# A change to a kernel

A Trainium2 kernel in raw Bass. Each change is traced through the code before it is run; then its result is given, and at the end why.

## The inputs

From the reference program:

~~~python
kernel_name = 'mk_conv_preact_d2_conv_nchw256_718ce3'
~~~

The reference program's inputs, by name, type and shape:

~~~text
x: float32 [4, 256, 64, 64]
L0_conv_w_off: float32 [27, 256, 3, 3]
L0_conv_b_off: float32 [27]
L0_conv_w_conv: float32 [256, 256, 3, 3]
L1_conv_w1: float32 [256, 256, 3, 3]
L1_conv_gamma1: float32 [256]
L1_conv_beta1: float32 [256]
L1_conv_w2: float32 [256, 256, 3, 3]
L1_conv_gamma2: float32 [256]
L1_conv_beta2: float32 [256]
~~~

## The kernel

This version passes the check below. Parts that the changes do not touch are left out, as marked.

~~~python
def build(nc, x, w_off, b_off, w_conv, w1, w2, bn_params, ident, group_avg, sel_hl, base, out):
    import concourse.bass as bass
    from concourse import mybir
    from contextlib import ExitStack
    F32, F32R, BF16, I32 = mybir.dt.float32, mybir.dt.float32r, mybir.dt.bfloat16, mybir.dt.int32
    ALU, ACT, AX = mybir.AluOpType, mybir.ActivationFunctionType, mybir.AxisListType
    ds = bass.ds
    NB, C, H, W = 4, 256, 64, 64
    CT = C // 128
    TAPS = 9
    RC = 8
    PX = RC * W
    NR = H // RC
    NCH = NB * NR
    PT = PX // 128
    NG = TAPS * PT
    RING = 12
    QP = 65
    NW = CT * TAPS * C
    EPS = 1e-5
    tbl = [nc.dram_tensor(f"quads{b}", (QP, QP, 4, C), F32).ap() for b in range(NB)]
    x1_d = nc.dram_tensor("x1", (NB, C, H, W), F32).ap()
    h1_d = nc.dram_tensor("h1", (NB, C, H, W), F32).ap()
    def rows_of(t, b, r0, n):
        v = t.rearrange("b (t c) h w -> b c t h w", c=128)
        return v[ds(b, 1), :, :, ds(r0, n), :].rearrange("b c t h w -> (b c) t (h w)")
    def flat(ap):
        return ap.rearrange("p t h w -> p t (h w)")
# ... lines 29 to 32 left out
    def need(eng, s, v):
        if not isinstance(v, int) or v > 0:
            eng.wait_ge(s, v)
    s_held = sem("held")
    def hold(eng, s, v):
        if isinstance(v, int) and v <= 0:
            return
        eng.wait_ge(s, v)
        eng.sem_inc(s_held, 1)
# ... lines 42 to 45 left out
    with outer, names:
# ... lines 47 to 50 left out
        class Chunk:
            def __init__(self, b, r, r_half, p, first, last):
                self.b, self.r, self.p, self.first, self.last = b, r, p, first, last
                self.n, self.half = b * NR + r, b * (NR // 2) + r_half
# ... lines 55 to 68 stand in the diff
            ST = sb(one, "ST", [128, 3, CT, PX])
            wconv = sb(one, "wconv", [128, CT, TAPS, C])
            woff = sb(one, "woff", [128, CT, TAPS, 64], F32R)
            xo = sb(one, "xo", [128, 2, CT, 10, W])
            xf = sb(one, "xf", [128, 2, CT, 10, W])
            po = sb(one, "po", [128, 2, 2, CT, 10, W + 2], F32R)
            pf = sb(one, "pf", [128, 2, 2, CT, 10, W + 2], F32R)
            yT = sb(one, "yT", [128, PT, C])
            om_c = sb(one, "om_c", [64, PX])
            om = sb(one, "om", [128, PT, 27])
            base_s = sb(one, "base_s", [128, NR, PT * 18])
            pos = sb(one, "pos", [128, 3, PT * 18])
            posi = sb(one, "posi", [128, PT * 18], I32)
            mk = sb(one, "mk", [128, 3, PT * TAPS])
            quad = sb(one, "quad", [128, NR, NG], I32)
            wts = sb(one, "wts", [128, NR, 4 * NG])
# ... lines 85 to 89 left out
            idn = sb(one, "idn", [128, 128])
            gavg = sb(one, "gavg", [128, 128])
# ... lines 92 to 95 left out
            st0 = sb(one, "st0", [128, CT, NR, 6])
            st1 = sb(one, "st1", [128, CT, NR, 6])
            mv = sb(one, "mv", [128, CT, 2])
            gm = sb(one, "gm", [128, CT, 2])
            gsq = sb(one, "gsq", [128, CT])
            sc0 = sb(one, "sc0", [128, CT])
            bi0 = sb(one, "bi0", [128, CT])
            sc1 = sb(one, "sc1", [128, CT])
            bi1 = sb(one, "bi1", [128, CT])
# ... lines 105 to 108 left out
            psX = ps(one, "psX", [128, 512])
            psT = ps(one, "psT", [128, CT, PX])
# ... lines 111 to 117 stand in the diff
            raw_off = ST[:, 0, :, :].rearrange("p t x -> p (t x)")[:, 0:CT * TAPS * 27].rearrange(
                "p (t k j) -> p t k j", t=CT, k=TAPS)
            zero_sb = xf[:, 0, :, :, :].rearrange("p t h w -> p (t h w)")[:, 0:2 * C]
# ... lines 121 to 123 left out
            z_stat = sem("z_stats_done")
# ... lines 125 to 127 left out
            s_gnst, s_gnmm, s_gnv, s_gnsq, s_gnok = sem("gn_moments"), sem("gn_group_sums"), sem("gn_var"), sem("gn_sqrt"), sem("gn_ready")
            s_gch, s_gsum = sem("gn_step"), sem("gn_aggregated")
            CREDIT = 2
            o_load = [sem(f"o_x_loaded{i}") for i in range(2)]
            o_y, o_hi, o_split, o_conv = sem("o_y_ready"), sem("o_hi_ready"), sem("o_split_ready"), sem("o_conv_done")
            o_tr, o_yt, o_tw = sem("o_y_transposed"), sem("o_yT_ready"), sem("o_table_written")
# ... lines 134 to 137 left out
            d_xl = [sem(f"d_xres_loaded{i}") for i in range(2)]
            d_x1, d_stat, d_store = sem("d_x1_ready"), sem("d_stats_done"), sem("d_x1_stored")
# ... lines 140 to 152 stand in the diff
            @block.sync
            def _(sp):
                for dst, src in ((idn[:], ident), (gavg[:], group_avg), (selhl[:], sel_hl),
# ... lines 156 to 158 left out
                    sp.dma_start(dst, src).then_inc(s_const, 16)
                sp.wait_ge(s_zero, 2)
                sp.dma_start(boff[0:27, :], b_off.rearrange("(a o) -> a o", o=1)).then_inc(s_const, 16)
                sp.sem_inc(f_store, CREDIT)
                sp.wait_ge(z_stat, CREDIT)
                def load_z(z):
                    hold(sp, z_stat, z.n - 1 + CREDIT)
                    sp.dma_start(xz[:, z.p], rows_of(x, z.b, z.r * RC, RC)).then_inc(z_load[z.p], 16)
                def one_time_loads():
                    sp.dma_start(stage, w1.rearrange("(t c) k o -> c t (k o)", c=128)).then_inc(s_wraw, 16)
                    sp.dma_start(wconv[:].rearrange("p t k o -> p t (k o)"),
                                 w_conv.rearrange("(t c) k o -> c t (k o)", c=128)).then_inc(s_wconv, 16)
                    table_border()
                def table_border():
                    sp.wait_ge(s_zero, 6)
                    rows = [tbl[b][y, :, 2 * q:2 * q + 2, :].rearrange("x q c -> x (q c)") for b in range(NB) for y, q in ((0, 0), (QP - 1, 1))]
                    cols = [tbl[b][:, xx, q, :] for b in range(NB) for xx, q in ((0, 0), (0, 2), (QP - 1, 1), (QP - 1, 3))]
                    for d in rows:
                        sp.dma_start(d, zero_sb[0:QP, 0:d.shape[1]]).then_inc(s_edge, 16)
                    sp.wait_ge(s_edge, 16 * len(rows))
                    for d in cols:
                        sp.dma_start(d, zero_sb[0:QP, 0:d.shape[1]]).then_inc(s_edge, 16)
                def store_x1(b, r, n):
                    hold(sp, d_x1, n + 1 + CREDIT)
                    sp.dma_start(rows_of(x1_d, b, r * RC, RC), x1c[:]).then_inc(d_store, 16)
                def load_f(f):
# ... lines 185 to 205 stand in the diff
                        if s == 1:
                            sp.wait_ge(s_edge, 16 * 6 * NB)
                        store_x1(s - 1, NR - 1, f.n + NR - 1)
                        hold(sp, d_store, 16 * (f.n + NR))
# ... lines 210 to 215 stand in the diff
                            for dy in range(2):
                                for dx in range(2):
                                    dst = tbl[o.b][ds(o.r * RC + h + 1 - dy, PT, step=2), 1 - dx:1 - dx + W, 2 * dy + dx, :]
                                    sp.dma_start(dst.rearrange("t x c -> x t c"),
                                                 yT[64 * h:64 * h + 64, :, :]).then_inc(o_tw, 16)
# ... lines 221 to 227 stand in the diff
            def _(pool):
                pool.memset(ones[:], 1.0).then_inc(s_zero, 1)
                pool.memset(boff[:], 0.0).then_inc(s_zero, 1)
                pool.memset(xf[:], 0.0).then_inc(s_zero, 1)
                pool.memset(po[:].bitcast(F32), 0.0).then_inc(s_zero, 1)
                pool.memset(pf[:].bitcast(F32), 0.0).then_inc(s_zero, 1)
                pool.memset(eps_t[:], EPS).then_inc(s_zero, 1)
                def emit(s, z, o, d, f):
                    if not d:
                        return
                    if d.first:
                        if s == 0:
                            pool.wait_ge(s_tern, 1)
                            pool.wait_ge(s_edge, 16 * 6 * NB)
                        hold(pool, o_tw, 128 * (d.n + NR))
                    hold(pool, o_idx, d.n + 1)
                    hold(pool, d_tr, TAPS * (d.n - 1) + CREDIT)
                    pool.tensor_copy(quad_c[:, d.p, :], quad[:, ds(d.r, 1), :].rearrange("p r i -> p (r i)")).then_inc(d_qpick, 1)
                    hold(pool, d_qpick, d.n + 1)
                    for i in range(NG):
                        if i % PT == RING % PT:
                            hold(pool, d_tr, TAPS * d.n + (i - RING) // PT + 1 + CREDIT)
                        pool.indirect_dma_start(
                            out=G[:, i % RING, :], out_offset=None, in_=tbl[d.b].rearrange("y x q c -> (y x) (q c)"),
                            in_offset=bass.IndirectOffsetOnAxis(ap=quad_c[:, d.p, i:i + 1], axis=0)).then_inc(d_g[i % RING], 16)
                schedule(pool, emit)
            @block.scalar
            def _(act):
# ... lines 256 to 258 left out
                def group_sqrt(norm):
                    act.wait_ge(s_gnv, NORMS.index(norm) + 1)
                    act.activation(gsq[:], gsq[:], ACT.Sqrt, bias=eps_t[:, 0:1]).then_inc(s_gnsq, 1)
                def om_evac(o):
                    act.wait_ge(o_conv, o.n + 1 + CREDIT)
                    act.activation(om_c[:], psA[0:64, :], ACT.Identity, bias=boff[:, 0:1], scale=1.0).then_inc(o_omc, 1)
                def om_turned(o):
                    act.wait_ge(o_om, o.n + 1)
                    need(act, o_idx, o.n)
# ... lines 268 to 277 stand in the diff
                            for t in range(PT):
                                i = PT * k + t
                                act.wait_ge(d_g[i % RING], 16 * (NG // RING * d.n + i // RING + 1))
                                g = G[:, i % RING, 0:C]
# ... lines 282 to 312 stand in the diff
                            act.wait_ge(f_stat, f.n + CREDIT)
# ... lines 314 to 331 stand in the diff
                def step(ins):
                    ins.then_inc(s_init, 1)
                    count[0] += 1
                    dve.wait_ge(s_init, count[0])
                for free in (f_split, o_split, d_x1, d_mac, z_stat, f_stat):
                    dve.sem_inc(free, CREDIT)
                dve.wait_ge(s_const, 112)
                dve.wait_ge(s_zero, 6)
                step(dve.memset(woff[:].bitcast(F32), 0.0))
                step(dve.tensor_copy(woff[:, :, :, 0:27], raw_off))
# ... lines 342 to 348 stand in the diff
                    step(dve.tensor_reduce(wst[:, 2:3], raw, AX.X, ALU.min))
                    dve.tensor_scalar(wst[:, 2:3], wst[:, 2:3], -1.0, None, ALU.mult).then_inc(s_wtr, 1)
                    dve.wait_ge(s_wrd, 2 * m + 1)
                    step(dve.tensor_reduce(wmm[:, 0:1], ps_w_row, AX.X, ALU.max))
                    dve.tensor_scalar(wmm[:, 1:3], idn[0:2, 0:2], wmm[:, 0:1], None, ALU.mult).then_inc(s_wtr, 1)
                    dve.wait_ge(s_wrd, 2 * m + 2)
                    step(dve.tensor_copy(wall[:, 0:3], ps_w[:, 0:3]))
                    step(dve.tensor_scalar(wall[:, 3:4], wall[:, 0:1], 1.0 / (C * C * TAPS), None, ALU.mult))
                    step(dve.tensor_tensor(wall[:, 1:2], wall[:, 1:2], wall[:, 3:4], ALU.subtract))
                    step(dve.scalar_tensor_tensor(wall[:, 2:3], wall[:, 2:3], -1.0, wall[:, 3:4], ALU.mult, ALU.subtract))
                    step(dve.tensor_tensor(wall[:, 4:5], wall[:, 1:2], wall[:, 2:3], ALU.subtract))
# ... lines 360 to 371 stand in the diff
                    ins.then_inc(s_gsum, 1)
                    dve.wait_ge(s_gsum, c + 1)
                    mean, var = mv[:, :, 0], mv[:, :, 1]
# ... lines 375 to 388 stand in the diff
                    dve.scalar_tensor_tensor(bias, gm[:, :, 0], -1.0, scale, ALU.mult, ALU.mult).then_inc(s_gnok, 1)
                def split(c, src, pad, y, hi, done, conv):
                    dve.wait_ge(y, c.n + 1)
                    dve.wait_ge(conv, c.n - 1 + CREDIT)
                    rows = slice(c.top, c.top + c.rows)
                    for t in range(CT):
                        i = dve.tensor_copy(pad[:, c.p, 0, t, rows, 1:W + 1], src[:, c.p, t, rows, :])
                    i.then_inc(hi, 1)
                    if c.first or c.last:
                        edge = 0 if c.first else 9
                        for part in range(2):
                            dve.memset(pad[:, c.p, part, :, edge, 1:W + 1].bitcast(F32), 0.0)
                    dve.wait_ge(hi, c.n + 1)
                    for t in range(CT):
                        i = dve.tensor_tensor(pad[:, c.p, 1, t, rows, 1:W + 1], src[:, c.p, t, rows, :],
                                              pad[:, c.p, 0, t, rows, 1:W + 1].bitcast(F32), ALU.subtract)
                    i.then_inc(done, 1)
                def finish_deform(b, r, n, p, half):
                    dve.wait_ge(d_conv, TAPS * (n + 1))
                    dve.wait_ge(d_xl[p], 16 * (half + 1))
                    need(dve, d_store, 16 * n)
                    dve.tensor_tensor(x1c[:], psD[:], xres[:, p], ALU.add).then_inc(d_x1, 1)
                    need(dve, d_x1, n + 1 + CREDIT)
                    for t in range(CT):
                        i = dve.bn_stats(st1[:, t, ds(r, 1), :].rearrange("p r s -> p (r s)"), x1c[:, t, :])
                    i.then_inc(d_stat, 1)
                def take_stats(z):
                    dve.wait_ge(z_load[z.p], 16 * (z.half + 1))
                    for t in range(CT):
                        i = dve.bn_stats(st0[:, t, ds(z.r, 1), :].rearrange("p r s -> p (r s)"), xz[:, z.p, t, :])
                    i.then_inc(z_stat, 1)
                def indices(o):
# ... lines 421 to 426 left out
                    v3 = lambda a: a.rearrange("p (t i) -> p t i", t=PT)
                    yx = lambda a, m: a.rearrange("p (t k m) -> p k t m", t=PT, m=2)[:, :, :, m]
                    kt = lambda a: a.rearrange("p (k t) -> p k t", t=PT)
# ... lines 430 to 440 left out
                    m9 = mk[:, 0, :].rearrange("p (t k) -> p k t", t=PT)
# ... lines 442 to 446 left out
                    go(dve.scalar_tensor_tensor(kt(mk[:, 1, :]), yx(Fl, 0), float(QP), yx(Fl, 1), ALU.mult, ALU.add))
# ... lines 448 to 454 stand in the diff
                        dve.tensor_copy(wts_c[:, d.p, :], wts[:, ds(d.r, 1), :].rearrange("p r i -> p (r i)")).then_inc(d_pick, 1)
                        dve.wait_ge(d_pick, d.n + 1)
                    for k in range(TAPS):
                        if d:
                            for q in range(1, 4):
                                for t in range(PT):
                                    i = PT * k + t
                                    g = G[:, i % RING, :]
                                    if q == 1:
                                        dve.wait_ge(d_m0, NG * d.n + i + 1 + CREDIT)
                                    else:
                                        dve.wait_ge(d_mac, 3 * NG * d.n + 3 * PT * k + PT * (q - 2) + t + 1 + CREDIT)
                                    dve.scalar_tensor_tensor(g[:, 0:C], g[:, q * C:(q + 1) * C], wts_c[:, d.p, q * NG + i:q * NG + i + 1],
                                                             g[:, 0:C], ALU.mult, ALU.add).then_inc(d_mac, 1)
                            if k == 0 and not d.first:
                                finish_deform(d.b, d.r - 1, d.n - 1, 1 - d.p, d.half if d.p else d.half - 1)
# ... lines 471 to 501 stand in the diff
            def _(pe):
                pe.wait_ge(s_zero, 6)
                pe.wait_ge(s_const, 112)
                def weight_extremes(m):
                    pe.wait_ge(s_wtr, 2 * m + 1)
                    pe.transpose(ps_w_row, wst[:, 1:3], idn[:]).then_inc(s_wrd, 1)
# ... lines 508 to 517 stand in the diff
                        for t in range(CT):
                            for part in range(2):
                                ins = pe.matmul(acc[:, oc, :].rearrange("p (h w) -> p h w", h=RC), w[:, t, tap, oc * m:(oc + 1) * m],
                                                pad[:, c.p, part, t, dy:dy + RC, dx:dx + W],
                                                start=(first and t == 0 and part == 0), stop=(last and t == CT - 1 and part == 1))
                    return ins
                def deform_tap(d, k):
                    pe.wait_ge(d_st, TAPS * d.n + k + 1)
                    if k == 0:
                        need(pe, d_x1, d.n + CREDIT)
                    for oc in range(CT):
                        for t in range(CT):
                            ins = pe.matmul(psD[:, oc, :], wconv[:, t, k, oc * 128:(oc + 1) * 128], ST[:, k % 3, t, :],
                                            start=(k == 0 and t == 0), stop=(k == TAPS - 1 and t == CT - 1))
# ... lines 532 to 538 stand in the diff
                def emit(s, z, o, d, f):
                    if s == -1 and o.first:
                        pe.wait_ge(s_woff, 1)
                    if s == 0 and d.first:
# ... lines 543 to 549 stand in the diff
                            for t in range(PT):
                                for c in range(CT):
                                    ins = pe.transpose(psT[:, c, t * 128:(t + 1) * 128],
                                                       G[:, (PT * k + t) % RING, c * 128:(c + 1) * 128], idn[:])
# ... lines 554 to 556 left out
                        if o:
                            for tap in O_TAPS.get(k, []):
                                if tap == 0:
                                    pe.wait_ge(o_split, o.n + 1 + CREDIT)
                                    need(pe, o_omc, o.n)
# ... lines 562 to 579 stand in the diff
                                    pe.wait_ge(f_split, f.n + 1 + CREDIT)
                                    pe.wait_ge(f_h, f.n + CREDIT)
                                ins = conv_tap(f, pf, qw, psF, tap, tap == 0, tap == TAPS - 1, 128)
                                if tap == TAPS - 1:
                                    ins.then_inc(f_conv, 1)
                    if d:
                        deform_tap(d, TAPS - 1)
                    if s == -1 and o.first:
# ... lines 588 to 597 stand in the diff
        two = ExitStack()
        names2 = ExitStack()
        with two, names2:
# ... lines 601 to 622 left out
            def batches(eng, emit):
                with eng.Fori(0, NB) as b:
                    walk(eng, lambda r, rh, p, first, last: emit(Chunk(b, r, rh, p, first, last)))
            block2 = two.enter_context(nc.Block())
            @block2.sync
            def _(sp):
                def emit(c):
                    hold(sp, g_split, c.n - 1 + CR)
                    sp.dma_start(flat(xg[:, c.p, :, c.top:c.top + c.rows, :]), rows_of(h1_d, c.b, c.y0, c.rows)).then_inc(g_load[c.p], 16)
                batches(sp, emit)
                hold(sp, g_conv, NCH + CR)
                def load_four(j):
                    for u in range(4):
                        b, r = j // 2, 4 * (j % 2) + u
                        hold(sp, e_st[u], 16 * j)
                        sp.dma_start(work[:, u, :].rearrange("p (t x) -> p t x", t=CT), rows_of(h1_d, b, r * RC, RC)).then_inc(e_lh[u], 16)
                        hold(sp, e_sum, 4 * j + u - 1 + CR)
                        sp.dma_start(work[:, 4 + u % 2, :].rearrange("p (t x) -> p t x", t=CT), rows_of(x1_d, b, r * RC, RC)).then_inc(e_lx[u % 2], 16)
                load_four(0)
                with sp.Fori(1, NCH // 4) as j:
                    load_four(j)
            @block2.gpsimd
            def _(pool):
                pool.memset(pg[:].bitcast(F32), 0.0).then_inc(g_zero, 1)
                def emit(c):
                    hold(pool, g_hi, c.n + 1)
                    rows = slice(c.top, c.top + c.rows)
                    if c.first or c.last:
                        edge = 0 if c.first else 9
                        for t in range(CT):
                            pool.memset(pg[:, c.p, 1, t, edge, 1:W + 1].bitcast(F32), 0.0)
                            pool.memset(pg[:, c.p, 0, t, edge, 1:W + 1].bitcast(F32), 0.0)
                    for t in range(CT):
                        i = pool.tensor_tensor(pg[:, c.p, 1, t, rows, 1:W + 1], xg[:, c.p, t, rows, :],
                                               pg[:, c.p, 0, t, rows, 1:W + 1].bitcast(F32), ALU.subtract)
                    i.then_inc(g_split, 1)
                pool.sem_inc(g_split, CR)
                batches(pool, emit)
                with pool.Fori(0, NCH // 4) as j:
                    for u in range(4):
                        hold(pool, e_sum, 4 * j + u + 1 + CR)
                        pool.dma_start(rows_of(out, j // 2, (4 * (j % 2) + u) * RC, RC),
                                       work[:, u, :].rearrange("p (t x) -> p t x", t=CT)).then_inc(e_st[u], 16)
                for u in range(4):
                    hold(pool, e_st[u], 16 * (NCH // 4))
            @block2.scalar
            def _(act):
                act.wait_ge(g_ag, 1)
                act.activation(sq[:], sq[:], ACT.Sqrt, bias=eps_t[:, 0:1]).then_inc(g_sq, 1)
                act.wait_ge(g_bn, 1)
                act.wait_ge(g_zero, 1)
                def emit(c):
                    act.wait_ge(g_load[c.p], 16 * (c.half + 1))
                    act.wait_ge(g_conv, c.n - 1 + CR)
                    rows = slice(c.top, c.top + c.rows)
                    for t in range(CT):
                        act.activation(pg[:, c.p, 0, t, rows, 1:W + 1], xg[:, c.p, t, rows, :], ACT.Relu,
                                       bias=bias_b[:, 0, t:t + 1], scale=scale_b[:, 0, t:t + 1])
                    for t in range(CT):
                        i = act.activation(xg[:, c.p, t, rows, :], xg[:, c.p, t, rows, :], ACT.Relu,
                                           bias=bias_b[:, 0, t:t + 1], scale=scale_b[:, 0, t:t + 1])
                    i.then_inc(g_hi, 1)
                batches(act, emit)
                act.wait_ge(g_ag, 2)
                act.activation(sq[:], sq[:], ACT.Sqrt, bias=eps_t[:, 0:1]).then_inc(g_sq, 1)
                act.wait_ge(g_bn, 2)
                with act.Fori(0, NCH // 4) as j:
                    def relu1(u):
                        act.wait_ge(e_lh[u], 16 * (j + 1))
                        for t in range(CT):
                            v = work[:, u, t * PX:(t + 1) * PX]
                            i = act.activation(v, v, ACT.Relu, bias=bias_b[:, 0, t:t + 1], scale=scale_b[:, 0, t:t + 1])
                        i.then_inc(e_r1, 1)
                    def relu2(u):
                        act.wait_ge(e_mac, 4 * j + u + 1)
                        for t in range(CT):
                            v = work[:, u, t * PX:(t + 1) * PX]
                            i = act.activation(v, v, ACT.Relu, bias=bias_b[:, 1, t:t + 1], scale=1.0)
# ... lines 701 to 707 left out
            def _(dve):
# ... lines 709 to 723 left out
                def emit(c):
                    dve.wait_ge(g_conv, c.n + 1 + CR)
                    dst = h2[:, :, ds(c.n * PX, PX)]
                    dve.tensor_copy(dst, psG[:, c.p]).then_inc(g_h, 1)
                    for t in range(CT):
                        i = dve.bn_stats(bn2_stats[:, t, ds(c.n, 1), :].rearrange("p r s -> p (r s)"), psG[:, c.p, t, :])
                    i.then_inc(g_stat, 1)
# ... lines 731 to 753 left out
            def _(pe):
                def emit(c):
                    pe.wait_ge(g_split, c.n + 1 + CR)
                    pe.wait_ge(g_stat, c.n - 1 + CR)
                    for tap in range(TAPS):
                        dy, dx = tap // 3, tap % 3
                        for oc in range(CT):
                            for t in range(CT):
                                for part in range(2):
                                    i = pe.matmul(psG[:, c.p, oc, :].rearrange("p (h w) -> p h w", h=RC), qw[:, t, tap, oc * 128:(oc + 1) * 128],
                                                  pg[:, c.p, part, t, dy:dy + RC, dx:dx + W],
                                                  start=(tap == 0 and t == 0 and part == 0),
                                                  stop=(tap == TAPS - 1 and t == CT - 1 and part == 1))
                    i.then_inc(g_conv, 1)
# ... lines 768 to 797 left out
~~~

## The check

Each version is built for the chip and then run in the instruction-level simulator with its race detector on. The run must end, and the outputs must be finite and agree with the reference within bounds. A version can fail by a data race, a semaphore race, a deadlock, NaN or inf, wrong values, a read of memory that it has not written, or a refusal by the build. The simulator fills memory that was never written with NaN and refuses most reads of bytes that still belong to an earlier tile. The race detector takes semaphore waits and drains, with what follows from them, as order. Queue order serves between TensorE's matmuls and transposes, except in the row-tile case below; on another engine it does not order a compute instruction's write after an earlier compute instruction's read, whatever the distance. It also counts as data races, when nothing orders them, two engines on one PSUM bank and 32-partition quadrant, reads included; two matmuls from different row tiles of one tiling mode into one bank and quadrant; and two Pool instructions in which different Q7 cores both read or both write the same 16 partitions, the cores being counted from each operand's start partition. A wait on an engine's compute instruction covers its earlier compute instructions. Most reads of SBUF or PSUM bytes last written under another tensor's name are refused, padding included.

## Change 1, to the kernel above

~~~diff
--- before.py
+++ after.py
@@ -55,14 +55,16 @@
                 self.top = 1 if first else 0
                 self.rows = 10 - (1 if first else 0) - (1 if last else 0)
                 self.y0 = r * RC - (0 if first else 1)
-            def before(self):
-                return Chunk(self.b, self.r - 1, self.half - self.b * (NR // 2) - (1 - self.p), 1 - self.p, False, False)
-        def walk(eng, emit):
+            def after(self):
+                return Chunk(self.b, self.r + 1, self.half - self.b * (NR // 2) + self.p, 1 - self.p, False,
+                             isinstance(self.r, int) and self.r + 1 == NR - 1)
+        def walk(eng, emit, peeled=1):
             emit(0, 0, 0, True, False)
-            with eng.Fori(0, NR // 2 - 1) as j:
+            with eng.Fori(0, (NR - 1 - peeled) // 2) as j:
                 emit(2 * j + 1, j, 1, False, False)
                 emit(2 * j + 2, j + 1, 0, False, False)
-            emit(NR - 1, NR // 2 - 1, 1, False, True)
+            for r in range(NR - peeled, NR):
+                emit(r, r // 2, r % 2, False, r == NR - 1)
         one = ExitStack()
         with one:
             G = sb(one, "G", [128, RING, 4 * C])
@@ -111,7 +113,8 @@
             psD = ps(one, "psD", [128, CT, PX])
             psF = ps(one, "psF", [128, CT, PX])
             ps_yT, ps_om = psX[:, 0:C], psX[:, 256:256 + PT * 27]
-            ps_gn = psF[:, 0, 0:2 * CT]
+            ps_gn0 = psX[:, 384:384 + 2 * CT]
+            ps_gn1 = psF[:, 0, 0:2 * CT]
             ps_w_row, ps_w = psD[0:2, 0, 0:128], psD[:, 1, 0:8]
             stage = G[:, 0:5, :].rearrange("p s c -> p (s c)")[:, 0:NW]
             tmpq = G[:, 5:10, :].rearrange("p s c -> p (s c)")[:, 0:NW]
@@ -140,13 +143,21 @@
             f_load = [sem(f"f_x1_loaded{i}") for i in range(2)]
             f_y, f_hi, f_split, f_conv = sem("f_y_ready"), sem("f_hi_ready"), sem("f_split_ready"), sem("f_conv_done")
             f_h, f_stat, f_store = sem("f_h1_ready"), sem("f_stats_done"), sem("f_h1_stored")
-            def schedule(eng, emit):
+            def schedule(eng, emit, ahead=False):
                 for s in range(-2, NB + 1):
                     def at(r, rh, p, first, last):
-                        emit(s, *(Chunk(b, r, rh, p, first, last) if 0 <= b < NB else None for b in (s + 2, s + 1, s, s - 1)))
-                    walk(eng, at)
-            O_TAPS = {1: [0, 1], 2: [2, 3], 3: [4], 4: [5, 6], 5: [7], 6: [8]}
-            F_TAPS = {2: [0], 3: [1, 2], 4: [3], 5: [4, 5], 6: [6], 7: [7, 8]}
+                        now = [Chunk(b, r, rh, p, first, last) if 0 <= b < NB else None for b in (s + 2, s + 1, s, s - 1)]
+                        if not ahead:
+                            return emit(s, *now)
+                        if last:
+                            then = (Chunk(s + 2, 0, 0, 0, True, False) if 0 <= s + 2 < NB else None, None)
+                        else:
+                            then = (now[1] and now[1].after(), now[3] and now[3].after())
+                        emit(s, *now, *then)
+                    walk(eng, at, 3 if ahead else 1)
+            O_TAPS = {0: [0, 1], 1: [2, 3], 2: [4, 5], 3: [6, 7], 4: [8]}
+            F_TAPS = {0: [0], 1: [1], 2: [2], 3: [3], 4: [4], 5: [5], 6: [6], 7: [7, 8]}
+            F_TAPS_FIRST = {3: [0, 1], 4: [2, 3], 5: [4, 5], 6: [6], 7: [7, 8]}
             NORMS = [(0, 0), (0, 1), (0, 2), (1, 0), (0, 3), (1, 1), (1, 2), (1, 3)]
             IXS = 13
             block = one.enter_context(nc.Block())
@@ -185,21 +196,19 @@
                     hold(sp, f_split, f.n - 1 + CREDIT)
                     sp.dma_start(flat(xf[:, f.p, :, f.top:f.top + f.rows, :]),
                                  rows_of(x1_d, f.b, f.y0, f.rows)).then_inc(f_load[f.p], 16)
-                def emit(s, z, o, d, f):
-                    if o:
-                        if s == -1 and o.first:
-                            one_time_loads()
-                        hold(sp, o_split, o.n - 1 + CREDIT)
-                        hold(sp, o_tr, PT * (o.n - 1) + CREDIT)
-                        sp.dma_start(flat(xo[:, o.p, :, o.top:o.top + o.rows, :]),
-                                     rows_of(x, o.b, o.y0, o.rows)).then_inc(o_load[o.p], 16)
-                    if f and not f.first:
-                        load_f(f)
+                def load_o(o):
+                    hold(sp, o_split, o.n - 1 + CREDIT)
+                    hold(sp, o_tr, PT * (o.n - 1) + CREDIT)
+                    sp.dma_start(flat(xo[:, o.p, :, o.top:o.top + o.rows, :]),
+                                 rows_of(x, o.b, o.y0, o.rows)).then_inc(o_load[o.p], 16)
+                def emit(s, z, o, d, f, o2, f2):
                     if d:
                         hold(sp, d_x1, d.n - 1 + CREDIT)
                         sp.dma_start(xres[:, d.p], rows_of(x, d.b, d.r * RC, RC)).then_inc(d_xl[d.p], 16)
                     if z:
                         load_z(z)
+                    if s == -1 and o.first:
+                        one_time_loads()
                     if d and not d.first:
                         store_x1(d.b, d.r - 1, d.n - 1)
                     if f and f.first:
@@ -210,6 +219,10 @@
                         load_f(f)
                         if s == NB:
                             sp.dma_start(stage, w2.rearrange("(t c) k o -> c t (k o)", c=128)).then_inc(s_wraw, 16)
+                    if f2:
+                        load_f(f2)
+                    if o2:
+                        load_o(o2)
                     if o:
                         hold(sp, o_yt, PT * (o.n + 1))
                         for h in range(2):
@@ -221,7 +234,7 @@
                     if f:
                         hold(sp, f_h, f.n + 1 + CREDIT)
                         sp.dma_start(rows_of(h1_d, f.b, f.r * RC, RC), h1c[:]).then_inc(f_store, 16)
-                schedule(sp, emit)
+                schedule(sp, emit, ahead=True)
                 hold(sp, f_store, 16 * NCH + CREDIT)
                 hold(sp, d_store, 16 * NCH)
             @block.gpsimd
@@ -268,10 +281,20 @@
                     act.activation(om[:].rearrange("p t j -> p (t j)"), ps_om, ACT.Copy).then_inc(o_sig, 1)
                     act.activation(mk[:, 0, :].rearrange("p (t k) -> p t k", t=PT),
                                    ps_om.rearrange("p (t j) -> p t j", t=PT)[:, :, 18:27], ACT.Sigmoid).then_inc(o_sig, 1)
-                def emit(s, z, o, d, f):
+                def normalise(c, src, load, scale, bias, ready, norm):
+                    hold(act, load[c.p], 16 * (c.half + 1))
+                    if c.first:
+                        act.wait_ge(s_gnok, NORMS.index(norm) + 1)
+                    for t in range(CT):
+                        v = src[:, c.p, t, c.top:c.top + c.rows, :]
+                        i = act.activation(v, v, ACT.Identity, bias=bias[:, t:t + 1], scale=scale[:, t:t + 1])
+                    i.then_inc(ready, 1)
+                def emit(s, z, o, d, f, o2, f2):
                     for k in range(TAPS):
                         if f and f.first and k == 1:
                             group_sqrt((1, f.b))
+                        if z and z.last and k == 5:
+                            group_sqrt((0, z.b))
                         if d:
                             if k == 0:
                                 act.wait_ge(d_pick, d.n + 1)
@@ -282,31 +305,23 @@
                                 act.activation(g, g, ACT.Copy, scale=wts_c[:, d.p, i:i + 1]).then_inc(d_m0, 1)
                             if k > 0:
                                 st_evac(d, k - 1)
-                        if o and k == 0:
-                            hold(act, o_load[o.p], 16 * (o.half + 1))
-                            if o.first:
-                                act.wait_ge(s_gnok, NORMS.index((0, o.b)) + 1)
-                            for t in range(CT):
-                                v = xo[:, o.p, t, o.top:o.top + o.rows, :]
-                                i = act.activation(v, v, ACT.Identity, bias=bi0[:, t:t + 1], scale=sc0[:, t:t + 1])
-                            i.then_inc(o_y, 1)
-                            if not o.first:
-                                om_evac(o.before())
-                        if o and k == 2 and not o.first:
-                            om_turned(o.before())
-                        if o and 3 <= k < 3 + PT:
-                            act.wait_ge(o_tr, PT * o.n + k - 2 + CREDIT)
-                            if k == 3:
+                        if o and 2 <= k < 2 + PT:
+                            act.wait_ge(o_tr, PT * o.n + k - 1 + CREDIT)
+                            if k == 2:
                                 need(act, o_tw, 128 * o.n)
-                            act.activation(yT[:, k - 3, :], ps_yT, ACT.Copy).then_inc(o_yt, 1)
-                        if f and k == 1:
-                            if f.first:
-                                act.wait_ge(s_gnok, NORMS.index((1, f.b)) + 1)
-                            hold(act, f_load[f.p], 16 * (f.half + 1))
-                            for t in range(CT):
-                                v = xf[:, f.p, t, f.top:f.top + f.rows, :]
-                                i = act.activation(v, v, ACT.Identity, bias=bi1[:, t:t + 1], scale=sc1[:, t:t + 1])
-                            i.then_inc(f_y, 1)
+                            act.activation(yT[:, k - 2, :], ps_yT, ACT.Copy).then_inc(o_yt, 1)
+                        if f and f.first and k == 1:
+                            normalise(f, xf, f_load, sc1, bi1, f_y, (1, f.b))
+                        if f2 and k == 4:
+                            normalise(f2, xf, f_load, sc1, bi1, f_y, None)
+                        if o2 and not o2.first and k == 5:
+                            normalise(o2, xo, o_load, sc0, bi0, o_y, None)
+                        if o and k == 5:
+                            om_evac(o)
+                        if o and k == 7:
+                            om_turned(o)
+                        if o2 and o2.first and k == 7:
+                            normalise(o2, xo, o_load, sc0, bi0, o_y, (0, o2.b))
                         if f and k == 8:
                             act.wait_ge(f_conv, f.n + 1 + CREDIT)
                             act.wait_ge(f_store, 16 * f.n + CREDIT)
@@ -314,18 +329,13 @@
                             act.activation(h1c[:], psF[:], ACT.Copy).then_inc(f_h, 1)
                     if d:
                         st_evac(d, TAPS - 1)
-                    if o and o.last:
-                        om_evac(o)
-                        om_turned(o)
-                    if z and z.last:
-                        group_sqrt((0, z.b))
                 def st_evac(d, k):
                     need(act, d_tr, TAPS * d.n + k + 1 + CREDIT)
                     need(act, d_conv, TAPS * d.n + k - 2)
                     act.activation(ST[:, k % 3], psT[:], ACT.Copy).then_inc(d_st, 1)
                 for free in (f_h, d_m0):
                     act.sem_inc(free, CREDIT)
-                schedule(act, emit)
+                schedule(act, emit, ahead=True)
             @block.vector
             def _(dve):
                 count = [0]
@@ -342,7 +352,7 @@
                 for t in range(CT):
                     i = dve.tensor_tensor(woff[:, t, :, 32:59], raw_off[:, t], woff[:, t, :, 0:27].bitcast(F32), ALU.subtract)
                 i.then_inc(s_woff, 1)
-                def ternary(m, raw):
+                def ternary_limits(m, raw):
                     dve.wait_ge(s_wraw, 16 * (m + 1))
                     dve.tensor_reduce(wst[:, 0:1], raw, AX.X, ALU.add)
                     dve.tensor_reduce(wst[:, 1:2], raw, AX.X, ALU.max)
@@ -360,12 +370,13 @@
                     step(dve.tensor_scalar(wall[:, 4:5], wall[:, 4:5], 1.0 / 3.0, None, ALU.mult))
                     step(dve.tensor_tensor(wall[:, 5:6], wall[:, 2:3], wall[:, 4:5], ALU.add))
                     step(dve.tensor_tensor(wall[:, 6:7], wall[:, 1:2], wall[:, 4:5], ALU.subtract))
+                def ternary_compare(raw):
                     step(dve.tensor_scalar(tmpq, raw, wall[:, 3:4], wall[:, 6:7], ALU.subtract, ALU.is_gt))
                     step(dve.tensor_scalar(raw, raw, wall[:, 3:4], wall[:, 5:6], ALU.subtract, ALU.is_lt))
                 def ternary_out():
                     dve.tensor_tensor(qw[:].rearrange("p t k o -> p (t k o)"), tmpq, stage, ALU.subtract).then_inc(s_tern, 1)
                 GS = 5
-                def group_norm(norm, stats, scale, bias):
+                def norm_moments(norm, stats):
                     c = NORMS.index(norm)
                     for t in range(CT):
                         ins = dve.bn_aggr(mv[:, t, :], stats[:, t].rearrange("p r s -> p (r s)"))
@@ -375,14 +386,18 @@
                     dve.tensor_tensor(gsq[:], mean, mean, ALU.mult).then_inc(s_gch, 1)
                     dve.wait_ge(s_gch, GS * c + 1)
                     dve.tensor_tensor(var, var, gsq[:], ALU.add).then_inc(s_gnst, 1)
+                def norm_variance(norm):
+                    c = NORMS.index(norm)
                     dve.wait_ge(s_gnmm, c + 1)
-                    dve.tensor_copy(gm[:].rearrange("p k m -> p (k m)"), ps_gn).then_inc(s_gch, 1)
+                    dve.tensor_copy(gm[:].rearrange("p k m -> p (k m)"), ps_gn1 if norm[0] else ps_gn0).then_inc(s_gch, 1)
                     dve.wait_ge(s_gch, GS * c + 2)
                     dve.tensor_tensor(gsq[:], gm[:, :, 0], gm[:, :, 0], ALU.mult).then_inc(s_gch, 1)
                     dve.wait_ge(s_gch, GS * c + 3)
                     dve.tensor_tensor(gsq[:], gm[:, :, 1], gsq[:], ALU.subtract).then_inc(s_gch, 1)
                     dve.wait_ge(s_gch, GS * c + 4)
                     dve.tensor_scalar(gsq[:], gsq[:], 0.0, None, ALU.max).then_inc(s_gnv, 1)
+                def norm_scale(norm, scale, bias):
+                    c = NORMS.index(norm)
                     dve.wait_ge(s_gnsq, c + 1)
                     dve.reciprocal(scale, gsq[:]).then_inc(s_gch, 1)
                     dve.wait_ge(s_gch, GS * c + 5)
@@ -448,7 +463,7 @@
                     if not (isinstance(o.b, int) and o.b == 0):
                         dve.wait_ge(d_qpick, o.n - NR + 1)
                     dve.tensor_copy(quad[:, ds(o.r, 1), :].rearrange("p r i -> p (r i)"), mk[:, 1, :]).then_inc(o_idx, 1)
-                def emit(s, z, o, d, f):
+                def emit(s, z, o, d, f, o2, f2):
                     if d:
                         need(dve, d_mac, 3 * NG * (d.n - 1) + CREDIT)
                         need(dve, d_m0, NG * (d.n - 1) + CREDIT)
@@ -471,31 +486,40 @@
                         if k == 0 and f and f.first:
                             finish_deform(s - 1, NR - 1, f.n + NR - 1, 1, f.half + NR // 2 - 1)
                             dve.wait_ge(d_stat, NR * s)
-                            group_norm((1, s - 1), st1, sc1[:], bi1[:])
-                        if o and k == 0:
-                            split(o, xo, po, o_y, o_hi, o_split, o_conv)
-                        if f and k == 1:
+                            norm_moments((1, s - 1), st1)
+                            norm_variance((1, s - 1))
+                            norm_scale((1, s - 1), sc1[:], bi1[:])
+                        if f and f.first and k == 1:
                             split(f, xf, pf, f_y, f_hi, f_split, f_conv)
-                        if o and k == 2 and not o.first:
-                            indices(o.before())
-                        if z and k == 4:
+                        if z and k == 2:
                             take_stats(z)
+                        if z and z.last and k == 3:
+                            dve.wait_ge(z_stat, NR * (s + 3) + CREDIT)
+                            norm_moments((0, z.b), st0)
+                        if z and z.last and k == 4:
+                            norm_variance((0, z.b))
+                        if z and z.last and k == 5:
+                            norm_scale((0, z.b), sc0[:], bi0[:])
+                        if f2 and k == 4:
+                            split(f2, xf, pf, f_y, f_hi, f_split, f_conv)
+                        if o2 and k == (7 if o2.first else 6):
+                            split(o2, xo, po, o_y, o_hi, o_split, o_conv)
+                        if o and k == 8:
+                            indices(o)
                     if f:
                         dve.wait_ge(f_h, f.n + 1 + CREDIT)
                         for t in range(CT):
                             ins = dve.bn_stats(bn1_stats[:, t, ds(f.n, 1), :].rearrange("p r s -> p (r s)"), h1c[:, t, :])
                         ins.then_inc(f_stat, 1)
                     if s == -1 and o.first:
-                        ternary(0, stage)
+                        ternary_limits(0, stage)
+                    if s == -1 and o.last:
+                        ternary_compare(stage)
                         ternary_out()
                     if s == NB and f.first:
-                        ternary(1, stage)
-                    if o and o.last:
-                        indices(o)
-                    if z and z.last:
-                        dve.wait_ge(z_stat, NR * (s + 3) + CREDIT)
-                        group_norm((0, z.b), st0, sc0[:], bi0[:])
-                schedule(dve, emit)
+                        ternary_limits(1, stage)
+                        ternary_compare(stage)
+                schedule(dve, emit, ahead=True)
                 dve.wait_ge(f_conv, NCH + CREDIT)
                 ternary_out()
             @block.tensor
@@ -508,10 +532,10 @@
                     pe.wait_ge(s_wtr, 2 * m + 2)
                     pe.matmul(ps_w[:, 0:1], ones[:], wst[:, 0:1], start=True, stop=True)
                     pe.matmul(ps_w[:, 1:3], ones[0:2, :], wmm[:, 1:3], start=True, stop=True).then_inc(s_wrd, 1)
-                def group_sums(norm, h1_chunks):
-                    need(pe, f_h, h1_chunks + CREDIT)
+                def group_sums(norm):
                     pe.wait_ge(s_gnst, NORMS.index(norm) + 1)
-                    pe.matmul(ps_gn, gavg[:], mv[:].rearrange("p k m -> p (k m)"), start=True, stop=True).then_inc(s_gnmm, 1)
+                    pe.matmul(ps_gn1 if norm[0] else ps_gn0, gavg[:], mv[:].rearrange("p k m -> p (k m)"),
+                              start=True, stop=True).then_inc(s_gnmm, 1)
                 def conv_tap(c, pad, w, acc, tap, first, last, m):
                     dy, dx = tap // 3, tap % 3
                     for oc in range(acc.shape[1]):
@@ -532,7 +556,6 @@
                     ins.then_inc(d_conv, 1)
                 def turn_om(o):
                     pe.wait_ge(o_omc, o.n + 1)
-                    need(pe, o_yt, PT * (o.n + 1))
                     for t in range(PT):
                         ins = pe.matmul(ps_om[:, t * 27:(t + 1) * 27], om_c[:, t * 128:(t + 1) * 128], selhl[:], start=True, stop=True)
                     ins.then_inc(o_om, 1)
@@ -543,7 +566,12 @@
                         pe.wait_ge(s_wconv, 16)
                     for k in range(TAPS):
                         if f and f.first and k == 1:
-                            group_sums((1, f.b), f.n)
+                            need(pe, f_h, f.n + CREDIT)
+                            group_sums((1, f.b))
+                        if z and z.last and k == 5:
+                            if o:
+                                pe.wait_ge(o_yt, PT * (o.n + 1))
+                            group_sums((0, z.b))
                         if d:
                             need(pe, d_mac, 3 * NG * d.n + 3 * PT * (k + 1) + CREDIT)
                             need(pe, d_st, TAPS * d.n + k)
@@ -562,18 +590,21 @@
                                 ins = conv_tap(o, po, woff, psA[0:64, :].rearrange("p (o x) -> p o x", o=1), tap, tap == 0, tap == TAPS - 1, 64)
                                 if tap == TAPS - 1:
                                     ins.then_inc(o_conv, 1)
-                            if k == 1 and not o.first:
-                                turn_om(o.before())
-                            if k == 2:
+                            if k == 6:
+                                pe.wait_ge(o_yt, PT * (o.n + 1))
+                                if z and z.last:
+                                    pe.wait_ge(s_gnv, NORMS.index((0, z.b)) + 1)
+                                turn_om(o)
+                            if k == 1:
                                 need(pe, o_sig, 2 * o.n)
-                            if 2 <= k < 2 + PT:
-                                need(pe, o_yt, PT * o.n + k - 2)
+                            if 1 <= k < 1 + PT:
+                                need(pe, o_yt, PT * o.n + k - 1)
                                 for c in range(CT):
                                     ins = pe.transpose(ps_yT[:, c * 128:(c + 1) * 128],
-                                                       xo[:, o.p, c, 1 + 2 * (k - 2):3 + 2 * (k - 2), :].rearrange("p h w -> p (h w)"), idn[:])
+                                                       xo[:, o.p, c, 1 + 2 * (k - 1):3 + 2 * (k - 1), :].rearrange("p h w -> p (h w)"), idn[:])
                                 ins.then_inc(o_tr, 1)
                         if f:
-                            for tap in F_TAPS.get(k, []):
+                            for tap in (F_TAPS_FIRST if f.first else F_TAPS).get(k, []):
                                 if tap == 0:
                                     if s == 1 and f.first:
                                         pe.wait_ge(s_tern, 1)
@@ -588,10 +619,6 @@
                         weight_extremes(0)
                     if s == NB and f.first:
                         weight_extremes(1)
-                    if o and o.last:
-                        turn_om(o)
-                    if z and z.last:
-                        group_sums((0, z.b), f.n + 1 if f else 0)
                 for free in (f_conv, o_conv, o_tr, d_tr):
                     pe.sem_inc(free, CREDIT)
                 schedule(pe, emit)
~~~

### Trace

1. The hunks in order.
- `Chunk.after` replaces `before`; `walk` gets `peeled`.
- `ps_gn` splits into `ps_gn0` (psX columns 384 to 387) and `ps_gn1` (psF).
- `schedule` gains `ahead`, passing `o2` and `f2`; O_TAPS and F_TAPS move, and F_TAPS_FIRST is new.
- SP: `load_o` and `load_f` run one chunk ahead, and `one_time_loads` follows `load_z`.
- ACT: `normalise` is new, `group_sqrt` for norm 0 moves to k == 5, yT evacuation moves to k 2..5, `om_evac` to 5 and `om_turned` to 7.
- DVE: ternary is split in two, the norm in three; stats move to k 2, norm parts to k 3, 4, 5, splits to 4 and 6 or 7, `indices` to 8.
- PE: `group_sums` for norm 0 moves to k == 5, `turn_om` to k 6, transposes to k 1..4.

2. Chunk numbers. NR = 8. With peeled = 3, `Fori(0, (8-1-3)//2)` gives j = 0, 1, so r = 1, 2, 3, 4; then 5, 6, 7 are plain integers with halves 2, 3, 3 and parities 1, 0, 1. With peeled = 1 it is three trips plus r = 7. Both cover eight chunks. `after()` from r = 4 (parity 0, half 2) gives r = 5, half 2, parity 1; from r = 6 it gives r = 7, half 3, last = True. From a loop register `last` is False, and the loop's greatest next r is 5, so no last chunk is mislabelled.

3. Stage s = -2. Only z exists (batch 0). At its last chunk, does o2 = Chunk(0, 0, ...) get its scale? DVE does moments at k 3, variance at k 4 and scale at k 5. PE at k == 5 has no o, so it goes straight to `group_sums`. ACT at k 5 waits for `s_gnv` 1, which DVE posts after `s_gnmm` 1. ACT then posts `s_gnsq`, DVE posts `s_gnok` 1, and `normalise` of o2 at k 7 waits for it. The DVE split at k 7 follows. SP has issued `load_o(o2)`: `hold(o_split, 0 - 1 + 2)` is met by the credit, and the `o_tr` hold is for -4 + 2, nothing to wait on. This stage runs through.

4. Norm numbering. NORMS gives (0,0), (0,1), (0,2), (1,0), (0,3), (1,1)... The (0, s+2) norms run at the end of stage s, and (1, s-1) at its start: (0,0) at -2, (0,1) at -1, (0,2) at 0, (1,0) then (0,3) at 1. The numbering matches.

5. Stage s = -1, ordinary chunk, o.n = 0. PE k 0 runs taps 0 and 1 after `o_split` 1 + 2, supplied in the previous step. PE k 1..4 transposes into psX; the second waits for `need(pe, o_yt, PT * o.n + k - 1)` = 1. ACT k 2 waits `o_tr` 1 + 2 and evacuates the first; the fourth is at ACT k 5. PE k 4 finishes tap 8, so ACT's `om_evac(o)` at k 5 is fed. PE k 6 waits for `o_yt` 4 before `turn_om`, and ACT reaches that fourth copy without needing `turn_om`. DVE `indices` at k 8 follows ACT k 7. Each wait points back to something already reachable.

6. The lookahead buffers. `load_o(o2)` for chunk n+1 reuses the xo slot of n-1. It waits `o_split` n + 2, meaning n splits, and `o_tr` 4n + 2, meaning the transposes of chunks 0..n-1. The split waits `conv` for n completed convolutions. So slot reuse is covered.

7. psX. Group sums go to columns 384..387 of the bank ACT reads yT and om from. Columns 256 to 363 hold om, so bytes are disjoint, yet bank conflicts count. PE guards this with `if o: pe.wait_ge(o_yt, PT * (o.n + 1))` before `group_sums((0, z.b))`. Earlier `ps_om` reads are covered by `need(pe, o_sig, 2 * o.n)` at k 1. Then `turn_om` waits for `s_gnv`, which comes after DVE's read of `ps_gn0`. The conflict is closed, but at the price of a wait on ACT.

8. Can ACT meet that wait? Take s = -1, last chunk: z.b = 1, z.last, o.b = 0, o.n = 7, PT = 512 / 128 = 4. PE at k == 5 waits for `o_yt` >= 4 * 8 = 32. ACT has posted 28 for chunks 0..6, then k 2, 3, 4 post 29, 30, 31. The 32nd comes from `if o and 2 <= k < 2 + PT` at k = 5.
In ACT's k = 5 body, however, `if z and z.last and k == 5: group_sqrt((0, z.b))` stands first, before the d block and the yT copy. It waits `act.wait_ge(s_gnv, NORMS.index((0,1)) + 1)` = 2.

9. Who posts `s_gnv` 2? Only `norm_variance((0, 1))` on DVE at k 4, after `dve.wait_ge(s_gnmm, 2)`. Only `group_sums` posts `s_gnmm`, and its second call is the one behind PE's wait for `o_yt` 32. The (1, b) norms start at s = 1, so none can supply the value.

10. Could credit hide the gap? The credit loops printed are `(f_h, d_m0)` on ACT, `(f_split, o_split, d_x1, d_mac, z_stat, f_stat)` on DVE and `(f_conv, o_conv, o_tr, d_tr)` on PE; SP credits `f_store`. `o_yt` and `s_gnv` appear in none, and SP's own `hold(sp, o_yt, PT * (o.n + 1))` assumes no credit. The count stays 31 against 32. The ScalarE program cannot pass its sequencer wait to reach the later copy.

11. Remaining places. At s = -1, `ternary_limits` uses psD and G before any d exists, and `weight_extremes(0)` matches it on PE at the first chunk. `zero_sb` in xf is read by the border DMAs before any f load. For f.first, `normalise` at ACT k 1 follows `group_sqrt`, and F_TAPS_FIRST begins at k 3. None of these fails before the cycle.

12. Weighing. ACT waits for DVE, DVE for PE, and PE for ACT's fourth yT copy, on every schedule, at the last chunk of stage -1. No race or bad read was found earlier. The forecast is a hang there.

Verdict before the run: it deadlocks (chance of passing: 3 in 100).

### Result

The version deadlocked.

~~~text
DeadlockException: Deadlock detected!
simulate(): machine quiescent with 14 timeline(s) still parked — deadlock:
  Core 0: DVE waits for PE, PE waits for ACT, ACT waits for DVE.
  The program has branches, so an instruction said to be still to come may never run.
  Core 0: DVE is stuck at I-8386 (TensorCopy, kernel.py:392): gn_group_sums (Sem116) is 1 and must be >= 2. PE I-17964 (Matmult, kernel.py:537) would add 1, but comes 1 instruction after I-17963, where PE is stuck; 6 more instructions would add to it.
  Core 0: PE is stuck at I-17963 (Ev
~~~

## Trying a fix

Steps 8 and 9 found it: DVE's `gn_group_sums` is 1 where 2 is needed, behind PE I-17963, and ACT waits for DVE in `group_sqrt`. A repair must put that wait after the fourth yT copy; k == 6 also keeps it before `normalise` at 7.

~~~diff
--- before.py
+++ after.py
@@ -294,5 +294,5 @@
                         if f and f.first and k == 1:
                             group_sqrt((1, f.b))
-                        if z and z.last and k == 5:
+                        if z and z.last and k == 6:
                             group_sqrt((0, z.b))
                         if d:
~~~

ACT can now post the fourth copy in its k 5 body, so PE runs `group_sums`, DVE posts `s_gnv`, and ACT takes the root at k 6. DVE's `norm_scale` waits at the end of k 5, but ACT has already fed that tap. PE's k 6 wait needs only `s_gnv`. The remaining risk is a race that the early hang hid, in the shifted loads, splits or PSUM reads; their printed waits look complete, so a pass is likely. Chance of passing: 84 in 100.

The patched version passed the check.

The pass confirms that the moved wait breaks the cycle; the patched version was not run on a chip. It cures the fault, giving up one slot of the root's lead. Below the yT copy at k 5 would serve too. "A repair must" is too strong: sums in a bank free of that copy would need no guard for that copy. "needs only `s_gnv`" is false: PE's k 6 also waits for `o_yt` and, in `turn_om`, for `o_omc`.

## Why change 1 failed

The deciding rule comes from the code: an engine cannot pass its own wait to reach the increment that another engine needs. Before the change, `group_sqrt((0, z.b))` ended ACT's body, behind all four yT copies. The sums went to psF and needed no guard for those copies; PE still waited for the same `o_yt` count in `turn_om(o)` just before them, which did no harm because ACT could reach every copy first. A chip would hang too: the Trainium skill's page on debugging hangs lists unsatisfiable semaphore waits as a cause.

The trace in hindsight. The forecast was right. Step 8 decided it by reading the order inside ACT's k 5 body and by counting the copies. Step 9 traced `s_gnv` back to the second `group_sums`, and step 10 ruled out credit from the printed loops. These deciding steps hold, and the pass of the patched version, which changes only ACT's slot for the root, bears them out.

Step 3's forecast that the first norm in stage -2 passes is settled by the semaphore standing at 1 in the failing run. The verdict rested on no left-out line.

To carry over. When work is moved into numbered slots of a software pipeline and a guard makes one engine wait for another's instruction, check whether that other engine, anywhere before that instruction, waits for something that depends on the guarded one. Check a stage where both chunks exist, since the first stage can pass without the guard.
